# A change to a kernel

A Trainium2 kernel in raw Bass. Each change is traced through the code before it is run; then its result is given, and at the end why.

## The inputs

The reference program's inputs, by name, type and shape:

~~~text
x: float32 [8, 64, 256, 256]
L0_conv_gamma: float32 [1]
L1_conv_z: float32 [1, 256, 33]
L1_conv_Xw1: float32 [33, 64]
L1_conv_Xb1: float32 [64]
L1_conv_Xw2: float32 [64, 64]
L1_conv_Xb2: float32 [64]
L1_conv_Xw3: float32 [64, 64]
L1_conv_Xb3: float32 [64]
L1_conv_Xwo: float32 [64, 64]
L1_conv_Xfreq: float32 [1, 64]
L1_conv_Yw1: float32 [33, 64]
L1_conv_Yb1: float32 [64]
L1_conv_Yw2: float32 [64, 64]
L1_conv_Yb2: float32 [64]
L1_conv_Yw3: float32 [64, 64]
L1_conv_Yb3: float32 [64]
L1_conv_Ywo: float32 [64, 64]
L1_conv_Yfreq: float32 [1, 64]
L1_conv_bias: float32 [64]
L2_conv_v: float32 [2, 1, 1, 256, 256]
L2_conv_conv_w: float32 [2, 64, 64]
L2_conv_tau: float32 [2, 1, 1, 256, 256]
L3_conv_z: float32 [1, 256, 33]
L3_conv_Xw1: float32 [33, 64]
L3_conv_Xb1: float32 [64]
L3_conv_Xw2: float32 [64, 64]
L3_conv_Xb2: float32 [64]
L3_conv_Xw3: float32 [64, 64]
L3_conv_Xb3: float32 [64]
L3_conv_Xwo: float32 [64, 64]
L3_conv_Xfreq: float32 [1, 64]
L3_conv_Yw1: float32 [33, 64]
L3_conv_Yb1: float32 [64]
L3_conv_Yw2: float32 [64, 64]
L3_conv_Yb2: float32 [64]
L3_conv_Yw3: float32 [64, 64]
L3_conv_Yb3: float32 [64]
L3_conv_Ywo: float32 [64, 64]
L3_conv_Yfreq: float32 [1, 64]
L3_conv_bias: float32 [64]
~~~

## The kernel

This version passes the check below. Parts that the changes do not touch are left out, as marked.

~~~python
from contextlib import ExitStack
import numpy as np
import concourse.bass as bass
from concourse import mybir
F32 = mybir.dt.float32
F32R = mybir.dt.float32r
BF16 = mybir.dt.bfloat16
ALU = mybir.AluOpType
ACT = mybir.ActivationFunctionType
AX_X = mybir.AxisListType.X
C = 64
N = 256
H = 128
EMB = 33
ORDER = 64
# ... lines 16 to 18 left out
CR = 5
ROWS = 4
CHUNKS = N // (2 * ROWS)
# ... lines 22 to 33 left out
    for row, coef in enumerate(order):
        level = 8 if coef < 2 else 8 - (int(coef).bit_length() - 1)
        at = 0 if coef < 2 else (coef - (N >> level)) << level
# ... lines 37 to 69 left out
        forward_stage(b, fwd=True, shrink=True, gram=True)
# ... lines 71 to 75 left out
def build(nc, x_pix, x_rows, gamma, zt, w1, w23, wo, b123, freq, bias, v, tau, cw, decay, signs_fwd, signs_inv,
          scales, twoeye, fulleye, zeros,
          block_fwd, block_inv, out):
    B = x_pix.shape[0]
    ctx = ExitStack()
    with ctx:
        def sb(name, shape, dt=F32):
            return ctx.enter_context(nc.sbuf_tensor(name, shape, dt))
# ... lines 84 to 91 stand in the diff
        img = sb("img", [128, 4, 2, N])
        mid = sb("mid", [128, 2, 2, N])
        x1 = sb("x1", [128, 2, 2, N])
        res = sb("res", [128, 2, 2, N])
        split_a = sb("split_a", [128, 2, 2, N], F32R)
        split_b = sb("split_b", [128, 2, 2, N], F32R)
# ... lines 98 to 103 stand in the diff
        s_fwd = sb("s_fwd", [128, 2, H + 2], F32R)
        s_inv = sb("s_inv", [128, 2, N], F32R)
        s_fwd_half = sb("s_fwd_half", [128, H], F32R)
# ... lines 107 to 114 stand in the diff
        bias1 = sb("bias1", [128, C])
        bias3 = sb("bias3", [128, C])
        gam = sb("gam", [C, 1])
        col = sb("col", [C, 8])
        ps = ctx.enter_context(nc.psum_tensor("ps", [128, 8, 512], F32))
        crows = [rows[:], split_a[:].rearrange("p a b n -> p (a b n)").bitcast(F32),
                 split_b[:].rearrange("p a b n -> p (a b n)").bitcast(F32), mag[:].rearrange("p b n -> p (b n)")]
        wide_held = pix[:].rearrange("p b j n -> p b (j n)")
        wide_mag = img[:].rearrange("p (b d) a n -> p b (d a n)", b=2)
        wide_pair = mid[:].rearrange("p b a n -> p b (a n)")
        wide_sgn = x1[:].rearrange("p b a n -> p (b a n)").bitcast(BF16).rearrange("p (b n) -> p b n", b=2)
        xrows = [pix[:, 0].rearrange("p j n -> p (j n)"), pix[:, 1].rearrange("p j n -> p (j n)"),
                 mag[:].rearrange("p b n -> p (b n)"), held[:].rearrange("p b n -> p (b n)")]
        last_res = [img[:, 2], img[:, 3]]
        staged = x1[:].rearrange("p a b n -> p a (b n)")
        spare = x1[:].rearrange("p a b n -> p (a b n)")
        att_s = spare[:, 0:C]
# ... lines 132 to 156 left out
        xrows_in = [sem(f"xrows_in{i}") for i in range(4)]
# ... lines 158 to 163 left out
        y_out = [sem("y_out0"), sem("y_out1")]
        soft_aux = sem("soft_aux")
        gram_chunk, gram_done = sem("gram_chunk"), sem("gram_done")
        att_copied, att_summed, soft_dve, exp_done, mix_2_ready, mix_t, mix_w_ready = (
            sem(n) for n in ("att_copied", "att_summed", "soft_dve", "exp_done", "mix_2_ready", "mix_t",
                             "mix_w_ready"))
        mix_mm, mix_copied = sem("mix_mm"), sem("mix_copied")
        f_mm1, f_mid, f_mm2, f_x1, f_mm3, f_hi, f_lo, f_mm4, f_copied, f_res = (
            sem("f_" + n) for n in ("mm1", "mid", "mm2", "x1", "mm3", "hi", "lo", "mm4", "copied", "res"))
        c_mm, c_copy, c_scaled, c_abs, c_sign, c_less, c_relu, c_mult, c_pair, c_field = (
            sem("c_" + n) for n in ("mm", "copy", "scaled", "abs", "sign", "less", "relu", "mult", "pair", "field"))
        i_hi, i_lo, i_mm5, i_detail, i_halves, i_mhi, i_mlo, i_mm6, i_img, i_mm7, i_mid, i_mm8, i_res = (
            sem("i_" + n) for n in ("hi", "lo", "mm5", "detail", "halves", "mhi", "mlo", "mm6", "img", "mm7", "mid",
                                    "mm8", "res"))
        block = ctx.enter_context(nc.Block())
        def pair_of_banks(d):
            return ps[:, 2 * d:2 * d + 2, :].rearrange("p b n -> p (b n)")
        def window(f, c):
            row = filt[f, bass.ds(c, 1), :, :]
            return bass.AP(row.tensor, row.offset, [[SHIFTS, H // SHIFTS], [SROW, SHIFTS], [1, N]])
        @block.sync
        def _(sp):
# ... lines 186 to 194 left out
            def load_pix(g, chunk, buf):
                sp.wait_ge(gram_chunk, GCH * g + chunk - 1 + CR)
                sp.nop(nofuse=True)
                src = x_pix[bass.ds(g, 1), bass.ds(chunk, 1), :, :].rearrange("b g p n -> (b g p) n")
                sp.dma_start(xrows[buf], src).then_inc(pix_in[buf], 16)
            def load_xrows(g, chunk, buf):
# ... lines 201 to 210 stand in the diff
                sp.dma_start(tab_b[:, d, :], window(LX1, c)).then_inc(ftab_in[d], 16)
            def inv_tables(c, d):
# ... lines 213 to 252 left out
            def inverse_stage(b, inv, mix):
                if mix:
                    g = b + 2
                    sp.wait_ge(gram_done, g + 1)
# ... lines 257 to 264 stand in the diff
                def step(h, j, on, r, slots):
                    head = isinstance(h, int) and h == 0
# ... lines 267 to 346 left out
        def _(pe):
# ... lines 348 to 350 left out
            def gram_edge(start):
                return nc.tensor.matmul(ps[:, 7, 0:2 * C], zero[:, :], zero[:, :],
                                        start=start, stop=not start, skip_group_check=True)
            def gram_part(uses, buf, j0, count, first):
# ... lines 355 to 362 stand in the diff
                if layer:
                    pe.wait_ge(act_init, layer)
                for f in range(4):
                    weights = f_w[:, 4 * (layer - 1) + f, :] if layer else f_w1[:, f, :]
                    points = f_h[:, N * f:N * f + N] if layer else f_zt[:, f // 2, :]
                    mm = nc.tensor.matmul(ps[0:ORDER, f, 0:N], weights, points, start=True, stop=True)
# ... lines 369 to 380 left out
            def haar_fwd(bank, src):
                for half in range(2):
                    for kh in range(2):
                        o_ps = ps[:, bank, N * half + (H - 2) * kh:N * half + (H - 2) * kh + H + 2]
                        mm = nc.tensor.matmul(o_ps, src[:, kh, H * half:H * half + H], s_fwd[:, kh, :].bitcast(F32),
                                              start=(kh == 0), stop=(kh == 1), skip_group_check=True)
                return mm
# ... lines 388 to 395 left out
            def haar_halves(bank, src, signs):
                for piece in range(2):
                    mm = nc.tensor.matmul(ps[:, bank, :], signs[:, :], src[:, piece].rearrange("p a n -> p (a n)"),
# ... lines 399 to 404 left out
            def att_turn(g):
                pe.wait_ge(mix_2_ready, g + 1)
                nc.tensor.matmul(ps[:, 6, 0:C], mix_2.rearrange("c s d -> c (s d)"), eye2[0:C, :],
# ... lines 408 to 413 stand in the diff
                pe.wait_ge(i_mlo, n - 1 + CR)
                haar_inv(bank, split_a).then_inc(i_mm5, 1)
            def forward_stage(b, fwd, shrink, gram):
                f0 = 64 * (b + 1)
                pe.wait_ge(mix_copied, 64 * (b + 2 if gram else B) + CR)
# ... lines 419 to 421 left out
                if not (isinstance(b, int) and b < 0):
                    pe.wait_ge(i_mlo, 64 * b + CR)
                    pe.wait_ge(i_img, 64 * b + CR)
                    pe.wait_ge(i_mid, 64 * b + CR)
                    pe.nop(nofuse=True)
# ... lines 427 to 461 stand in the diff
                        pe.wait_ge(f_mid, n + CR)
                        toeplitz(0, img[:, j], tab_a[:, j]).then_inc(f_mm1, 1)
# ... lines 464 to 485 stand in the diff
                        pe.wait_ge(f_res, n - 3 + CR)
                        haar_halves(3, split_b, s_fwd_half).then_inc(f_mm4, 1)
# ... lines 488 to 494 left out
            def inverse_stage(b, inv, mix):
                g = b + 2
                if not inv:
                    att_sum(g)
# ... lines 499 to 516 stand in the diff
                    if on[1]:
                        pe.wait_ge(i_mhi, n + CR)
                        pe.wait_ge(i_mlo, n + CR)
                        pe.wait_ge(i_img, n - 1 + CR)
# ... lines 521 to 542 left out
            def last_shrink(b):
                pe.wait_ge(i_mlo, 64 * b + CR)
                pe.wait_ge(i_img, 64 * b + CR)
                pe.wait_ge(i_mid, 64 * b + CR)
                pe.wait_ge(i_res, 64 * b + CR)
                def products(q, j):
                    src = crows[j // 2]
# ... lines 550 to 571 stand in the diff
                    if on[2]:
                        turns(q - 1 + (j + 6) // 8, (j - 2) % 8)
                quads(pe, 8, 2, step, size=8)
            timeline(pe, B, forward_stage, inverse_stage, last_shrink)
        @block.scalar
        def _(act):
            for s in (mix_copied, f_mid, f_hi, f_copied, c_abs, c_sign, c_relu, i_hi, i_mhi, i_img, i_mid):
                act.sem_inc(s, CR)
            for s in coef_out + mixed_out + y_out:
                act.sem_inc(s, 16)
            for layer in range(3):
# ... lines 583 to 585 left out
            nc.scalar.activation(s_fwd[:], f_sf, ACT.Copy).then_inc(act_init, 1)
            nc.scalar.activation(s_inv[:], f_si, ACT.Copy).then_inc(act_init, 1)
# ... lines 588 to 593 left out
            def halved(t):
                return t.rearrange("p (a n) -> p a n", a=2)
            def forward_stage(b, fwd, shrink, gram):
# ... lines 597 to 637 stand in the diff
                        d = j - 3
                        act.wait_ge(f_mm4, n - 2 + CR)
                        if draining and j >= 1:
                            act.wait_ge(f_x1, f0 + 64 + CR)
                            nc.scalar.activation(last_res[j - 1], halved(ps[:, 3, :]), ACT.Copy).then_inc(f_copied, 1)
# ... lines 643 to 660 left out
            def inverse_stage(b, inv, mix):
# ... lines 662 to 667 left out
                def step(h, j, on, r, slots):
                    n = 64 * b + 4 * h + j
                    def mix_copy(m):
                        act.wait_ge(mix_mm, 64 * g + 16 * r + m + 1 + CR)
                        act.wait_ge(mixed_out[m % 2], 16 * (32 * g + 8 * r + m // 2) + 16)
                        nc.scalar.activation(staged[:, m % 2], ps[:, 6 + m % 2, :], ACT.Copy).then_inc(mix_copied, 1)
# ... lines 674 to 681 stand in the diff
                    if on[1]:
# ... lines 683 to 685 left out
                        nc.scalar.activation(split_b[:, 0], halved(ps[:, d % 2, :]), ACT.Copy).then_inc(i_mhi, 1)
# ... lines 687 to 694 left out
                    if on[3]:
# ... lines 696 to 698 left out
                        nc.scalar.activation(mid[:, d % 2], halved(ps[:, 3, :]), ACT.Copy).then_inc(i_mid, 1)
# ... lines 700 to 703 left out
                        att_exp(g)
                inverse_rounds(act, 3, inv, mix, step)
            def last_shrink(b):
                def step(q, j, on):
# ... lines 708 to 718 stand in the diff
                quads(act, 16, 1, step)
            timeline(act, B, forward_stage, inverse_stage, last_shrink)
        @block.vector
        def _(dve):
            for s in (f_x1, f_lo, f_res, c_scaled, c_less, c_field, i_detail, i_halves, i_mlo, i_res):
# ... lines 724 to 728 left out
            def link(ins, to=None):
                nonlocal n_init
                n_init += 1
                ins.then_inc(dve_init, 1)
                dve.wait_ge(dve_init, n_init)
            dve.wait_ge(consts_in, 16 * 21)
            for layer in range(3):
                dve.wait_ge(pe_init, layer + 1)
                for f in range(4):
                    ins = nc.vector.tensor_scalar(f_y[:, N * f:N * f + N], ps[0:ORDER, f, 0:N],
# ... lines 739 to 743 left out
                for part_ in (turn1, turn2, turn3):
                    link(nc.vector.scalar_tensor_tensor(out=f_y, in0=f_k, scalar=-part_, in1=f_y,
# ... lines 746 to 752 stand in the diff
                link(nc.vector.scalar_tensor_tensor(out=f_out[:, f, 0:N], in0=ps[0:C, f, 0:N], scalar=scale,
                                                    in1=f_dec, op0=ALU.mult, op1=ALU.mult))
            link(nc.vector.tensor_tensor(tau_t[:].rearrange("p a k i -> p (a k i)"), f_tau, f_sc, ALU.mult))
            dve.sem_inc(dve_init, 100 - n_init)
            dve.sem_inc(dve_init, 1)
# ... lines 758 to 764 stand in the diff
                nc.vector.reduce_max(col[:, 0:1], ps[0:C, 6, 0:C], AX_X).then_inc(soft_dve, 1)
# ... lines 766 to 770 left out
            def att_weights(g):
# ... lines 772 to 774 left out
                nc.vector.tensor_tensor(col[:, 5:6], col[:, 4:5], gam[:], ALU.mult).then_inc(soft_aux, 1)
                dve.wait_ge(soft_aux, 2 * g + 2)
                for s in range(2):
                    ins = nc.vector.scalar_tensor_tensor(out=mix_2[:, s, :], in0=prob, scalar=col[:, 5:6],
                                                         in1=eye2[0:C, :], op0=ALU.mult, op1=ALU.add)
# ... lines 780 to 810 stand in the diff
                        d = j - 4
                        draining = isinstance(q, int) and q == 16
                        tile = last_res[d + 2] if draining and j >= 2 else res[:, d % 2]
                        mean, detail = tile[0:1, 0, :], tile[0:1, 1, :]
                        dve.wait_ge(f_copied, n - 4 + 1 + CR)
# ... lines 816 to 834 stand in the diff
                        dve.wait_ge(f_mm3, n - 1 - 1 + CR)
                        nc.vector.scalar_tensor_tensor(out=x1[:, d % 2], in0=img[:, d % 4],
                                                       scalar=bias1[:, bass.ds(4 * q + d, 1)], in1=halved(ps[:, 1, :]),
                                                       op0=ALU.mult, op1=ALU.add).then_inc(f_x1, 1)
                    if fwd and on[2]:
                        dve.wait_ge(f_hi, n - 1 + CR)
                        nc.vector.tensor_tensor(split_b[:, 1], halved(ps[:, 2, :]), split_b[:, 0].bitcast(F32),
                                                ALU.subtract).then_inc(f_lo, 1)
                quads(dve, 16, 4 if fwd else 1, step)
                if shrink:
                    dve.wait_ge(c_field, 64 * b + 64 + CR)
# ... lines 846 to 851 stand in the diff
                nc.vector.tensor_copy(detail_row, right).then_inc(i_detail, 1)
                dve.wait_ge(i_detail, n + 1 + CR)
                nc.vector.tensor_tensor(right, left, detail_row, ALU.subtract)
                nc.vector.tensor_tensor(left, left, detail_row, ALU.add).then_inc(i_halves, 1)
            def inverse_stage(b, inv, mix):
# ... lines 857 to 891 left out
                if inv:
# ... lines 893 to 922 stand in the diff
            timeline(dve, B, forward_stage, inverse_stage, last_shrink)
        @block.gpsimd
        def _(pool):
            for s in (c_mult, c_pair, i_lo):
# ... lines 927 to 941 stand in the diff
                def step(h, j, on, r, slots):
                    n = 64 * b + 4 * h + j
                    if on[0]:
                        src = field[:, :, bass.ds(4 * h + j, 1), :].rearrange("p a o n -> p (a o) n")
                        pool.wait_ge(i_hi, n + 1 + CR)
# ... lines 947 to 949 left out
                if inv:
                    pool.wait_ge(c_field, 64 * b + 64 + CR)
                    pool.nop(nofuse=True)
                    inverse_rounds(pool, 0, inv, mix, step)
            def last_shrink(b):
                def step(q, j, on):
# ... lines 956 to 968 stand in the diff
def layout(inputs):
    a = {k: np.asarray(t) for k, t in inputs.items()}
    order_w, order_h = haar_order(True), haar_order(False)
    signs, logs = haar_signs(order_w)
# ... lines 973 to 979 stand in the diff
    arrays["w23"] = np.stack([a[f + w] for w in ("w2", "w3") for f in FILTERS], axis=1)
    arrays["wo"] = np.stack([a[f + "wo"] for f in FILTERS], axis=1)
    arrays["b123"] = np.stack([a[f + w] for w in ("b1", "b2", "b3") for f in FILTERS], axis=1)
# ... lines 983 to 997 stand in the diff
    fwd = (signs * np.exp2(-logs)[:, None]).astype(np.float32).T
    arrays["signs_fwd"] = np.stack([fwd[0:H, 0:H + 2], fwd[H:N, H - 2:N]], axis=1)
# ... lines 1000 to 1005 left out
    arrays["zeros"] = np.zeros((128, 2 * C), np.float32)
# ... lines 1007 to 1013 stand in the diff
    from concourse.bass_utils import run_bass_kernel_spmd
    arrays = layout(inputs)
# ... lines 1016 to 1022 left out
~~~

## The check

Each version is built for the chip and then run in the instruction-level simulator with its race detector on. The run must end, and the outputs must be finite and agree with the reference within bounds. A version can fail by a data race, a semaphore race, a deadlock, NaN or inf, wrong values, a read of memory that it has not written, or a refusal by the build. The simulator fills memory that was never written with NaN and refuses most reads of bytes that still belong to an earlier tile. The race detector takes semaphore waits and drains, with what follows from them, as order. Queue order serves between TensorE's matmuls and transposes, except in the row-tile case below; on another engine it does not order a compute instruction's write after an earlier compute instruction's read, whatever the distance. It also counts as data races, when nothing orders them, two engines on one PSUM bank and 32-partition quadrant, reads included; two matmuls from different row tiles of one tiling mode into one bank and quadrant; and two Pool instructions in which different Q7 cores both read or both write the same 16 partitions, the cores being counted from each operand's start partition. A wait on an engine's compute instruction covers its earlier compute instructions. Most reads of SBUF or PSUM bytes last written under another tensor's name are refused, padding included.

## Change 1, to the kernel above

~~~diff
--- before.py
+++ after.py
@@ -84,8 +84,8 @@
         def sem(name):
             return ctx.enter_context(nc.semaphore(name))
         filt = nc.dram_tensor("filt", (4, C, SHIFTS, SROW), F32, kind="Internal").ap()
-        coef = nc.dram_tensor("coef", (B, C, H, 2 * N), F32, kind="Internal").ap()
-        mixed = nc.dram_tensor("mixed", (C, H, 2 * N), F32, kind="Internal").ap()
+        coef = nc.dram_tensor("coef", (B, 2, C, H // 2, 2 * N), F32, kind="Internal").ap()
+        mixed = nc.dram_tensor("mixed", (4, C, H // 4, 2 * N), F32, kind="Internal").ap()
         field = sb("field", [128, 2, C, N])
         tab_a = sb("tab_a", [128, 4, N])
         tab_b = sb("tab_b", [128, 4, N])
@@ -98,6 +98,7 @@
         rows = sb("rows", [128, 4 * N])
         pix = sb("pix", [128, 2, GP, 2 * C])
         held = sb("held", [128, 2, 512])
+        diff = sb("diff", [128, 2, 512])
         sgn = sb("sgn", [128, 2, 512], BF16)
         mag = sb("mag", [128, 2, 512])
         pair_sum = sb("pair_sum", [128, 2, N])
@@ -107,8 +108,8 @@
         s_inv_half = sb("s_inv_half", [128, H], F32R)
         v_t = sb("v_t", [128, 2, CHUNKS, 16])
         tau_t = sb("tau_t", [128, 2, CHUNKS, 16])
-        mix_w = sb("mix_w", [128, 2 * C])
-        chan_w = sb("chan_w", [128, 4 * C])
+        mix_w = sb("mix_w", [128, C])
+        chan_w = sb("chan_w", [128, 2 * C])
         eye = sb("eye", [128, 128])
         eye2 = sb("eye2", [128, C])
         zero = sb("zero", [128, 2 * C])
@@ -201,10 +202,12 @@
                 src = x_rows[bass.ds(g, 1), :, bass.ds(chunk, 1), :].rearrange("b p k n -> (b p) (k n)")
                 sp.dma_start(xrows[buf], src).then_inc(xrows_in[buf], 16)
             def load_img(c, d):
-                src = mixed[bass.ds(c, 1), :, :].rearrange("o p n -> p (o n)")
+                of_c = mixed[:, bass.ds(c, 1), :, :]
+                per_c = H // 4 * 2 * N
+                src = bass.AP(of_c.tensor, of_c.offset, [[2 * N, H // 4], [C * per_c, 4], [1, 2 * N]])
                 sp.dma_start(img[:, d].rearrange("p a n -> p (a n)"), src).then_inc(img_in[d], 16)
             def load_coef(b, chunk, buf):
-                rows_of = coef[bass.ds(b, 1), :, :, :].rearrange("o c (s t) n -> (o c s) (t n)", s=2)
+                rows_of = coef[bass.ds(b, 1), :, :, :, :].rearrange("o s c t n -> (o s c) (t n)")
                 sp.dma_start(crows[buf], rows_of[:, bass.ds(1024 * chunk, 1024)]).then_inc(crows_in[buf], 16)
             def fwd_tables(c, d):
                 sp.dma_start(tab_a[:, d, :], window(LY1, c)).then_inc(ftab_in[d], 16)
@@ -257,8 +260,6 @@
                     sp.nop(nofuse=True)
                     if inv:
                         sp.wait_ge(c_pair, 128 * b + 128 + CR)
-                        sp.nop(nofuse=True)
-                        sp.wait_ge(c_sign, 128 * b + 128 + CR)
                         sp.nop(nofuse=True)
                     for buf in range(4):
                         load_xrows(g, buf, buf)
@@ -355,8 +356,10 @@
                 if first:
                     pe.wait_ge(pix_in[buf], 16 * uses + 16)
                 for j in range(j0, j0 + count):
-                    mm = nc.tensor.matmul(ps[:, 7, 0:2 * C], pix[:, buf, j, :], pix[:, buf, j, :],
-                                          start=False, stop=False, skip_group_check=True)
+                    for e in range(2):
+                        own = pix[:, buf, j, C * e:C * e + C]
+                        mm = nc.tensor.matmul(ps[C * e:C * e + C, 7, 0:C], own, own,
+                                              start=False, stop=False, skip_group_check=True)
                 return mm
             gram_edge(True)
             for layer in range(4):
@@ -408,6 +411,22 @@
                                  start=True, stop=True).then_inc(mix_t, 1)
             pe.wait_ge(dve_init, 101)
             pe.wait_ge(act_init, 7)
+            def row_products(bank, src, half):
+                for a in range(2):
+                    for t in range(2):
+                        at = 512 * t + N * a + H * half
+                        for s in range(2):
+                            o_ps = ps[:, bank + s, :].rearrange("p (i a t c) -> p i a t c", i=2, a=2, t=2)
+                            mm = nc.tensor.matmul(o_ps[:, :, a, t, :], src[C * s:C * s + C, at:at + H],
+                                                  chan_w[C * s:C * s + C, :], start=True, stop=True)
+                return mm
+            def row_turns(bank, src, half):
+                o_ps = ps[:, bank, :].rearrange("p (c a t s) -> p a t s c", a=2, t=2, s=2)
+                for a in range(2):
+                    for t in range(2):
+                        at = 512 * t + N * a + H * half
+                        mm = nc.tensor.transpose(o_ps[:, a, t], src[:, at:at + H], eye[:, :])
+                return mm
             def inverse_width(n, bank):
                 pe.wait_ge(i_hi, n + 1 + CR)
                 pe.wait_ge(i_lo, n + 1 + CR)
@@ -427,35 +446,26 @@
                 def step(q, j, on):
                     n = f0 + 4 * q + j
                     d = 4 * q + j
-                    def product(a):
-                        src = crows[j // 2]
-                        if j % 2 == 0 and a == 0:
+                    def products():
+                        if j % 2 == 0:
                             pe.wait_ge(crows_in[j // 2], 16 * (16 * b + q) + 16)
-                        pe.wait_ge(c_relu, 2 * (64 * b + d) + a - 1 + CR)
-                        o_ps = ps[:, 4 + a, :].rearrange("p (i c h) -> p i c h", i=2, h=4)
-                        for t in range(2):
-                            at = 512 * t + N * a + H * (j % 2)
-                            mm = nc.tensor.matmul(o_ps[:, :, :, 2 * t:2 * t + 2], src[:, at:at + H], chan_w[:, :],
-                                                  start=True, stop=True)
-                        mm.then_inc(c_mm, 1)
+                        pe.wait_ge(c_less, 64 * b + d + CR)
+                        row_products(4, crows[j // 2], j % 2).then_inc(c_mm, 1)
                     def turn():
                         src = crows[j // 2]
                         pe.wait_ge(c_field, 64 * b + d + CR)
-                        for a in range(2):
-                            o_ps = ps[:, 6, N * a:N * a + N].rearrange("p (c h) -> p c h", h=4)
-                            for t in range(2):
-                                at = 512 * t + N * a + H * (j % 2)
-                                mm = nc.tensor.transpose(o_ps[:, :, 2 * t:2 * t + 2], src[:, at:at + H], eye[:, :])
-                        mm.then_inc(c_copy, 1)
-                    def gram_half(second):
+                        row_turns(6, src, j % 2).then_inc(c_copy, 1)
+                    def gram_four():
                         e = j - 1
                         uses = (GCH // 2) * (b + 2) + q + e // 2 // 2
-                        mm = gram_part(uses, (e // 2) % 2, 4 * (e % 2) + 2 * second, 2, e % 2 == 0 and not second)
-                        if e % 2 and second:
+                        mm = gram_part(uses, (e // 2) % 2, 4 * (e % 2), 4, e % 2 == 0)
+                        if e % 2:
                             mm.then_inc(gram_chunk, 1)
                     opening = isinstance(q, int) and q == 0 and j < 2
                     if shrink and on[0] and not opening:
-                        product(0)
+                        products()
+                    if gram and on[1] and not opening:
+                        gram_four()
                     if fwd and on[0]:
                         pe.wait_ge(img_in[j], 16 * (16 * (b + 1) + q) + 16)
                         pe.wait_ge(ftab_in[j], 32 * (16 * (b + 1) + q) + 32)
@@ -464,22 +474,18 @@
                     if shrink and opening:
                         if j == 0:
                             pe.wait_ge(i_res, 64 * b + CR)
-                        product(0)
-                    if shrink and on[0]:
-                        product(1)
-                    if gram and on[1]:
-                        gram_half(0)
+                        products()
+                    if gram and on[1] and opening:
+                        gram_four()
+                    if fwd and on[2]:
+                        pe.wait_ge(f_x1, n - 1 + CR)
+                        pe.wait_ge(f_lo, n - 2 + CR)
+                        haar_fwd(2, x1[:, j % 2]).then_inc(f_mm3, 1)
                     if fwd and on[1]:
                         d1 = j - 1
                         pe.wait_ge(f_mid, n + CR)
                         pe.wait_ge(f_x1, n - 1 + CR)
                         toeplitz(1, mid[:, d1 % 2], tab_b[:, d1 % 4]).then_inc(f_mm2, 1)
-                    if gram and on[1]:
-                        gram_half(1)
-                    if fwd and on[2]:
-                        pe.wait_ge(f_x1, n - 1 + CR)
-                        pe.wait_ge(f_lo, n - 2 + CR)
-                        haar_fwd(2, x1[:, j % 2]).then_inc(f_mm3, 1)
                     if fwd and on[3]:
                         pe.wait_ge(f_hi, n - 2 + CR)
                         pe.wait_ge(f_lo, n - 2 + CR)
@@ -499,18 +505,21 @@
                     att_turn(g)
                 def step(h, j, on, r, slots):
                     n = 64 * b + 4 * h + j
-                    def mix_one(m):
-                        e = 64 * g + 16 * r + m
-                        chunk = m // 2
+                    def mix_four(chunk):
+                        pe.wait_ge(xrows_in[chunk % 4], 16 * (8 * g + 2 * r + chunk // 4) + 16)
+                        pe.wait_ge(mix_w_ready, g + 1)
+                        pe.wait_ge(mix_copied, 64 * g + 16 * r + 2 * chunk + CR)
+                        pe.nop(nofuse=True)
+                        for half in range(2):
+                            for s in range(2):
+                                mm = nc.tensor.matmul(ps[C * half:C * half + C, 6 + s, :], mix_w[C * s:C * s + C, :],
+                                                      xrows[chunk % 4][C * s:C * s + C, 512 * half:512 * half + 512],
+                                                      start=True, stop=True)
+                                if half:
+                                    mm.then_inc(mix_mm, 1)
+                    for m in slots:
                         if m % 2 == 0:
-                            pe.wait_ge(xrows_in[chunk % 4], 16 * (8 * g + 2 * r + chunk // 4) + 16)
-                        pe.wait_ge(mix_w_ready, g + 1)
-                        pe.wait_ge(mix_copied, e - 1 + CR)
-                        nc.tensor.matmul(ps[:, 6 + m % 2, :], mix_w[:, :],
-                                         xrows[chunk % 4][:, 512 * (m % 2):512 * (m % 2) + 512],
-                                         start=True, stop=True).then_inc(mix_mm, 1)
-                    for m in slots:
-                        mix_one(m)
+                            mix_four(m // 2)
                     head = isinstance(h, int) and h == 0
                     if on[0] and not (head and j == 0 and b < B - 1):
                         inverse_width(n, j % 2)
@@ -550,22 +559,11 @@
                     if j % 2 == 0:
                         pe.wait_ge(crows_in[j // 2], 16 * ((16 * b if j < 4 else 0) + q) + 16)
                     pe.wait_ge(c_relu, 128 * b + 8 * q + j - 1 + CR)
-                    for a in range(2):
-                        o_ps = ps[:, 2 * (j % 2) + a, :].rearrange("p (i c h) -> p i c h", i=2, h=4)
-                        for t in range(2):
-                            at = 512 * t + N * a + H * (j % 2)
-                            mm = nc.tensor.matmul(o_ps[:, :, :, 2 * t:2 * t + 2], src[:, at:at + H], chan_w[:, :],
-                                                  start=True, stop=True)
-                    mm.then_inc(c_mm, 1)
+                    row_products(2 * (j % 2), src, j % 2).then_inc(c_mm, 1)
                 def turns(q, j):
                     src = crows[j // 2]
                     pe.wait_ge(c_field, 64 * b + 8 * q + j - 1 + CR)
-                    for a in range(2):
-                        o_ps = ps[:, 4 + j % 2, N * a:N * a + N].rearrange("p (c h) -> p c h", h=4)
-                        for t in range(2):
-                            at = 512 * t + N * a + H * (j % 2)
-                            mm = nc.tensor.transpose(o_ps[:, :, 2 * t:2 * t + 2], src[:, at:at + H], eye[:, :])
-                    mm.then_inc(c_copy, 1)
+                    row_turns(4 + j % 2, src, j % 2).then_inc(c_copy, 1)
                 def step(q, j, on):
                     if on[0]:
                         products(q, j)
@@ -597,41 +595,41 @@
                 f0 = 64 * (b + 1)
                 def step(q, j, on):
                     n = f0 + 4 * q + j
-                    u = 2 * (64 * b + 4 * q + j)
-                    def absolute(a):
-                        act.wait_ge(c_scaled, u + a + 1 + CR)
-                        nc.scalar.activation(ps[:, 4 + a, :], held[:, a], ACT.Abs).then_inc(c_abs, 1)
-                    def sign(a):
-                        act.wait_ge(c_mult, u + a - 1 + CR)
-                        nc.scalar.activation(sgn[:, a], held[:, a], ACT.Sign).then_inc(c_sign, 1)
-                    def relu(a):
-                        act.wait_ge(c_less, u + a + 1 + CR)
-                        act.wait_ge(c_pair, u + a - 1 + CR)
-                        nc.scalar.activation(mag[:, a], ps[:, 4 + a, :], ACT.Relu).then_inc(c_relu, 1)
-                    if fwd and on[0]:
-                        act.wait_ge(f_mm1, n + 1 + CR)
-                        act.wait_ge(f_mm2, n - 1 + CR)
-                        nc.scalar.activation(mid[:, j % 2], halved(ps[:, 0, :]), ACT.Copy).then_inc(f_mid, 1)
+                    m = 64 * b + 4 * q + j
+                    def absolute_and_sign():
+                        act.wait_ge(c_scaled, m + 1 + CR)
+                        nc.scalar.activation(pair_of_banks(2), held[:].rearrange("p s n -> p (s n)"), ACT.Abs)\
+                            .then_inc(c_abs, 1)
+                        act.wait_ge(c_mult, 2 * m + CR)
+                        nc.scalar.activation(sgn[:].rearrange("p s n -> p (s n)"),
+                                             held[:].rearrange("p s n -> p (s n)"), ACT.Sign).then_inc(c_sign, 1)
+                    def relu(s):
+                        act.wait_ge(c_less, m + 1 + CR)
+                        act.wait_ge(c_pair, 2 * m + s - 1 + CR)
+                        nc.scalar.activation(mag[:, s], diff[:, s], ACT.Relu).then_inc(c_relu, 1)
                     if shrink and on[0]:
-                        absolute(0)
-                        sign(0)
-                        absolute(1)
-                        sign(1)
+                        absolute_and_sign()
                         relu(0)
                     def store():
                         d = j - 4
                         act.wait_ge(f_res, n - 4 + 1 + CR)
                         act.nop(nofuse=True)
-                        dst = coef[bass.ds(b + 1, 1), bass.ds(4 * q + d, 1), :, :].rearrange("b o p n -> p (b o n)")
+                        of_c = coef[bass.ds(b + 1, 1), :, bass.ds(4 * q + d, 1), :, :]
+                        dst = bass.AP(of_c.tensor, of_c.offset,
+                                      [[2 * N, H // 2], [C * H // 2 * 2 * N, 2], [1, 2 * N]])
                         tile = last_res[d + 2] if draining and j >= 2 else res[:, d % 2]
                         act.dma_start(dst, tile.rearrange("p a n -> p (a n)")).then_inc(coef_out[d % 2], 16)
                     draining = isinstance(q, int) and q == 16
-                    if fwd and on[4] and not draining:
-                        store()
                     if fwd and on[2]:
                         act.wait_ge(f_mm3, n - 1 + CR)
                         act.wait_ge(f_mm4, n - 2 + CR)
                         nc.scalar.activation(split_b[:, 0], halved(ps[:, 2, :]), ACT.Copy).then_inc(f_hi, 1)
+                    if fwd and on[4] and not draining:
+                        store()
+                    if fwd and on[0]:
+                        act.wait_ge(f_mm1, n + 1 + CR)
+                        act.wait_ge(f_mm2, n - 1 + CR)
+                        nc.scalar.activation(mid[:, j % 2], halved(ps[:, 0, :]), ACT.Copy).then_inc(f_mid, 1)
                     if shrink and on[0]:
                         relu(1)
                     if fwd and on[3]:
@@ -674,8 +672,8 @@
                     def mix_store(m):
                         act.wait_ge(mix_copied, 64 * g + 16 * r + m + 1 + CR)
                         act.nop(nofuse=True)
-                        rows_of = mixed.rearrange("c (s t) n -> (c s) (t n)", s=2)
-                        act.dma_start(rows_of[:, bass.ds(512 * (16 * r + m), 512)], staged[:, m % 2])\
+                        rows_of = mixed[2 * (m % 2):2 * (m % 2) + 2].rearrange("g c t n -> (g c) (t n)")
+                        act.dma_start(rows_of[:, bass.ds(512 * (8 * r + m // 2), 512)], staged[:, m % 2])\
                             .then_inc(mixed_out[m % 2], 16)
                     if on[0] and not (isinstance(h, int) and h == 0 and j < 2 and b < B - 1):
                         inverse_hi(n, 4 * h + j)
@@ -708,11 +706,11 @@
                     u = 128 * b + 4 * q + j
                     if on[1]:
                         d = (j - 1) % 2
-                        act.wait_ge(c_less, u - 1 + 1 + CR)
+                        act.wait_ge(c_less, 64 * b + 4 * q + j - 1 + 1 + CR)
                         act.wait_ge(c_pair, u - 1 - 1 + CR)
                         nc.scalar.activation(wide_mag[:, d], pair_of_banks(d), ACT.Relu).then_inc(c_relu, 1)
                     if on[0]:
-                        act.wait_ge(c_scaled, u + 1 + CR)
+                        act.wait_ge(c_scaled, 64 * b + 4 * q + j + 1 + CR)
                         nc.scalar.activation(pair_of_banks(j % 2), wide_held[:, j % 2], ACT.Abs).then_inc(c_abs, 1)
                         act.wait_ge(c_mult, u - 1 + CR)
                         nc.scalar.activation(wide_sgn[:, j % 2], wide_held[:, j % 2], ACT.Sign).then_inc(c_sign, 1)
@@ -746,7 +744,6 @@
                                                         op0=ALU.mult, op1=ALU.add))
                 link(nc.vector.tensor_scalar(f_y, f_y, pi, -pi, ALU.min, ALU.max))
             link(nc.vector.memset(f_out, 0.0))
-            link(nc.vector.memset(mix_w[:], 0.0))
             dve.wait_ge(pe_init, 4)
             for f in range(4):
                 scale = 1.0 / (2 * N) if f in (LX1, LX3) else 1.0
@@ -758,7 +755,7 @@
             def att_copy(g):
                 dve.wait_ge(gram_done, g + 1)
                 for e in range(2):
-                    ins = nc.vector.tensor_copy(att_s[C * e:C * e + C, :], ps[C * e:C * e + C, 7, C * e:C * e + C])
+                    ins = nc.vector.tensor_copy(att_s[C * e:C * e + C, :], ps[C * e:C * e + C, 7, 0:C])
                 ins.then_inc(att_copied, 1)
             def att_rev(g):
                 dve.wait_ge(att_summed, g + 1)
@@ -780,31 +777,19 @@
                 ins.then_inc(mix_2_ready, 1)
             def att_place(g):
                 dve.wait_ge(mix_t, g + 1)
-                for s in range(2):
-                    dst = mix_w[C * s:C * s + C, :].rearrange("p (c s) -> p c s", s=2)[:, :, s]
-                    ins = nc.vector.tensor_copy(dst, ps[C * s:C * s + C, 6, 0:C])
-                ins.then_inc(mix_w_ready, 1)
+                nc.vector.tensor_copy(mix_w[:, :], ps[:, 6, 0:C]).then_inc(mix_w_ready, 1)
             def forward_stage(b, fwd, shrink, gram):
                 f0 = 64 * (b + 1)
                 def step(q, j, on):
                     n = f0 + 4 * q + j
                     u = 2 * (64 * b + 4 * q + j)
-                    grouped = "p (i c h) -> p i c h"
-                    def table(t, a):
-                        at = t[:, j % 2, bass.ds(2 * q + j // 2, 1), 8 * a:8 * a + 8]
-                        return at.rearrange("p o (i h) -> p (o i) h", h=4).unsqueeze(2).to_broadcast([128, 2, C, 4])
-                    def scale(a):
-                        dve.wait_ge(c_mm, u + a + 1 + CR)
-                        dve.wait_ge(c_sign, u + a - 1 + CR)
-                        nc.vector.tensor_tensor(held[:, a].rearrange(grouped, i=2, h=4),
-                                                ps[:, 4 + a, :].rearrange(grouped, i=2, h=4), table(v_t, a), ALU.mult)\
-                            .then_inc(c_scaled, 1)
-                    def less(a):
-                        bank = ps[:, 4 + a, :].rearrange(grouped, i=2, h=4)
-                        dve.wait_ge(c_abs, u + a + 1 + CR)
-                        nc.vector.tensor_tensor(bank, bank, table(tau_t, a), ALU.subtract).then_inc(c_less, 1)
+                    m = 64 * b + 4 * q + j
+                    banks = pair_of_banks(2).rearrange(grouped, y=16)
                     if shrink and on[0]:
-                        scale(0)
+                        dve.wait_ge(c_mm, m + 1 + CR)
+                        dve.wait_ge(c_sign, m + CR)
+                        nc.vector.tensor_tensor(held[:].rearrange("p s n -> p (s n)").rearrange(grouped, y=16), banks,
+                                                table(v_t, q, j), ALU.mult).then_inc(c_scaled, 1)
                     if fwd and shrink and isinstance(q, int) and q == 16 and j == 3:
                         inverse_halves(64 * b, 0)
                     if fwd and on[4]:
@@ -816,19 +801,19 @@
                         nc.vector.tensor_tensor(mean, mean, ps[0:1, 3, N:2 * N], ALU.add)
                         nc.vector.tensor_tensor(detail, ps[0:1, 3, 0:N], detail, ALU.subtract).then_inc(f_res, 1)
                     if shrink and on[0]:
-                        scale(1)
-                        less(0)
+                        dve.wait_ge(c_abs, m + 1 + CR)
+                        dve.wait_ge(c_relu, 2 * m + CR)
+                        nc.vector.tensor_tensor(diff[:].rearrange("p s n -> p (s n)").rearrange(grouped, y=16), banks,
+                                                table(tau_t, q, j), ALU.subtract).then_inc(c_less, 1)
                     if shrink and on[1]:
                         d = j - 1
                         dve.wait_ge(c_pair, u + CR)
                         dve.wait_ge(c_copy, 64 * b + 4 * q + j + CR)
                         dst = field[:, d % 2].rearrange("p c (a h) -> p a c h", a=2)
                         dst = dst[:, :, :, bass.ds(4 * (2 * q + d // 2), 4)]
-                        nc.vector.tensor_tensor(dst, pair_sum[:].rearrange("p a (c h) -> p a c h", h=4),
-                                                ps[:, 6, :].rearrange("p (a c h) -> p a c h", a=2, h=4),
+                        nc.vector.tensor_tensor(dst, pair_sum[:].rearrange("p a n -> p (a n)").rearrange(by_channel, a=2, h=4),
+                                                ps[:, 6, :].rearrange(by_channel, a=2, h=4),
                                                 ALU.add).then_inc(c_field, 1)
-                    if shrink and on[0]:
-                        less(1)
                     if fwd and on[1]:
                         d = j - 1
                         dve.wait_ge(f_mm2, n + CR)
@@ -846,6 +831,11 @@
                     dve.nop(nofuse=True)
             def halved(t):
                 return t.rearrange("p (a n) -> p a n", a=2)
+            grouped = "p (y c) -> p y c"
+            by_channel = "p (c a h) -> p a c h"
+            def table(of, q, j):
+                at = of[:, j % 2, bass.ds(2 * q + j // 2, 1), :].rearrange("p o y -> p (o y)")
+                return at.unsqueeze(2).to_broadcast([128, 16, C])
             def inverse_halves(n, bank):
                 left, right = ps[0:1, bank, 0:N], ps[0:1, bank, N:2 * N]
                 dve.wait_ge(i_mm5, n + 1 + CR)
@@ -893,30 +883,25 @@
                     inverse_rounds(dve, 3, inv, mix, step)
             def last_shrink(b):
                 def step(q, j, on):
-                    u = 128 * b + 4 * q + j
-                    grouped = "p (x c h) -> p x c h"
-                    def table(t):
-                        at = t[:, j % 2, bass.ds(2 * q + j // 2, 1), :].rearrange("p o (x h) -> p (o x) h", h=4)
-                        return at.unsqueeze(2).to_broadcast([128, 4, C, 4])
+                    u, m = 128 * b + 4 * q + j, 64 * b + 4 * q + j
+                    banks = pair_of_banks(j % 2).rearrange(grouped, y=16)
                     if on[0]:
-                        dve.wait_ge(c_mm, u + 1 + CR)
-                        dve.wait_ge(c_sign, u - 1 + CR)
-                        nc.vector.tensor_tensor(wide_held[:, j % 2].rearrange(grouped, x=4, h=4),
-                                                pair_of_banks(j % 2).rearrange(grouped, x=4, h=4), table(v_t), ALU.mult)\
-                            .then_inc(c_scaled, 1)
+                        dve.wait_ge(c_mm, m + 1 + CR)
+                        dve.wait_ge(c_sign, m - 1 + CR)
+                        nc.vector.tensor_tensor(wide_held[:, j % 2].rearrange(grouped, y=16), banks, table(v_t, q, j),
+                                                ALU.mult).then_inc(c_scaled, 1)
                     if on[3]:
                         d = j - 3
                         dve.wait_ge(c_pair, u - 3 + 1 + CR)
                         dve.wait_ge(c_copy, 64 * b + 4 * q + j - 3 + 1 + CR)
                         dst = field[:, d % 2].rearrange("p c (a h) -> p a c h", a=2)
                         dst = dst[:, :, :, bass.ds(4 * (2 * q + d // 2), 4)]
-                        nc.vector.tensor_tensor(dst, wide_pair[:, d % 2].rearrange("p (a c h) -> p a c h", a=2, h=4),
-                                                ps[:, 4 + d % 2, :].rearrange("p (a c h) -> p a c h", a=2, h=4),
+                        nc.vector.tensor_tensor(dst, wide_pair[:, d % 2].rearrange(by_channel, a=2, h=4),
+                                                ps[:, 4 + d % 2, :].rearrange(by_channel, a=2, h=4),
                                                 ALU.add).then_inc(c_field, 1)
                     if on[0]:
-                        less = pair_of_banks(j % 2).rearrange(grouped, x=4, h=4)
-                        dve.wait_ge(c_abs, u + 1 + CR)
-                        nc.vector.tensor_tensor(less, less, table(tau_t), ALU.subtract).then_inc(c_less, 1)
+                        dve.wait_ge(c_abs, m + 1 + CR)
+                        nc.vector.tensor_tensor(banks, banks, table(tau_t, q, j), ALU.subtract).then_inc(c_less, 1)
                 quads(dve, 16, 3, step)
                 dve.wait_ge(c_field, 64 * b + 64 + CR)
                 dve.nop(nofuse=True)
@@ -927,15 +912,17 @@
                 pool.sem_inc(s, CR)
             def forward_stage(b, fwd, shrink, gram):
                 def step(q, j, on):
-                    for a in range(2):
-                        u = 2 * (64 * b + 4 * q + j) + a
-                        pool.wait_ge(c_relu, u + 1 + CR)
-                        pool.wait_ge(c_sign, u + 1 + CR)
-                        nc.gpsimd.tensor_tensor(mag[:, a], mag[:, a], sgn[:, a], ALU.mult).then_inc(c_mult, 1)
-                        pool.wait_ge(c_mult, u + 1 + CR)
-                        pool.wait_ge(c_field, 64 * b + 4 * q + j + CR)
-                        nc.gpsimd.tensor_tensor(pair_sum[:, a], mag[:, a, 0:N], mag[:, a, N:2 * N], ALU.add)\
-                            .then_inc(c_pair, 1)
+                    m = 64 * b + 4 * q + j
+                    for s in range(2):
+                        pool.wait_ge(c_relu, 2 * m + s + 1 + CR)
+                        pool.wait_ge(c_sign, m + 1 + CR)
+                        nc.gpsimd.tensor_tensor(mag[:, s], mag[:, s], sgn[:, s], ALU.mult).then_inc(c_mult, 1)
+                    for s in range(2):
+                        pool.wait_ge(c_mult, 2 * m + s + 1 + CR)
+                        pool.wait_ge(c_field, m + CR)
+                        row = mag[:, s].rearrange("p (i y c) -> p i y c", i=2, y=4)
+                        both_rows = pair_sum[:].rearrange("p a n -> p (a n)").rearrange("p (c y s) -> p s y c", y=4, s=2)
+                        nc.gpsimd.tensor_tensor(both_rows[:, s], row[:, 0], row[:, 1], ALU.add).then_inc(c_pair, 1)
                 if shrink:
                     quads(pool, 16, 0, step)
             def inverse_stage(b, inv, mix):
@@ -956,13 +943,13 @@
                     u = 128 * b + 4 * q + j
                     d = j % 2
                     pool.wait_ge(c_relu, u + 1 + CR)
-                    pool.wait_ge(c_sign, u + 1 + CR)
+                    pool.wait_ge(c_sign, 64 * b + 4 * q + j + 1 + CR)
                     nc.gpsimd.tensor_tensor(wide_mag[:, d], wide_mag[:, d], wide_sgn[:, d], ALU.mult).then_inc(c_mult, 1)
                     pool.wait_ge(c_mult, u + 1 + CR)
                     pool.wait_ge(c_field, 64 * b + 4 * q + j - 1 + CR)
-                    both = wide_mag[:, d].rearrange("p (a i n) -> p a i n", a=2, i=2)
-                    nc.gpsimd.tensor_tensor(wide_pair[:, d].rearrange("p (a n) -> p a n", a=2),
-                                            both[:, :, 0, :], both[:, :, 1, :], ALU.add).then_inc(c_pair, 1)
+                    both = wide_mag[:, d].rearrange("p (s i y c) -> p s i y c", s=2, i=2, y=4)
+                    nc.gpsimd.tensor_tensor(wide_pair[:, d].rearrange("p (c y s) -> p s y c", y=4, s=2),
+                                            both[:, :, 0], both[:, :, 1], ALU.add).then_inc(c_pair, 1)
                 quads(pool, 16, 0, step)
             timeline(pool, B, forward_stage, inverse_stage, last_shrink)
 FILTERS = ["L1_conv_X", "L1_conv_Y", "L3_conv_X", "L3_conv_Y"]
@@ -973,7 +960,8 @@
     x = a["x"]
     nb = x.shape[0]
     arrays = {"x_pix": x.reshape(nb, C, GCH, H, 2 * GP).transpose(0, 2, 3, 4, 1).reshape(nb, GCH, H, 2 * GP * C),
-              "x_rows": x.reshape(nb, C, N, 2, 2, C).transpose(0, 4, 1, 5, 3, 2).reshape(nb, 2 * C, CHUNKS, 4 * N),
+              "x_rows": x.reshape(nb, C, N, 2, CHUNKS, 2, 2).transpose(0, 5, 1, 4, 6, 3, 2)
+              .reshape(nb, 2 * C, CHUNKS, 4 * N),
               "gamma": a["L0_conv_gamma"]}
     arrays["zt"] = np.stack([a[f"L{l}_conv_z"][0, ::-1].T for l in (1, 3)], axis=1)
     arrays["w1"] = np.stack([a[f + "w1"] for f in FILTERS], axis=1)
@@ -983,15 +971,12 @@
     arrays["freq"] = np.stack([a[f + "freq"][0] for f in FILTERS], axis=1)
     arrays["bias"] = np.stack([a["L1_conv_bias"], a["L3_conv_bias"]])
     def per_pixel(t):
-        t = t.reshape(2, N, N)[:, order_h][:, :, order_w].reshape(2, 2, 2, CHUNKS, 2, 2, H)
-        return np.ascontiguousarray(t.transpose(6, 5, 3, 1, 0, 4, 2)).reshape(H, -1)
+        t = t.reshape(2, N, N)[:, order_h][:, :, order_w].reshape(2, 2, CHUNKS, 2, 2, 2, H)
+        return np.ascontiguousarray(t.transpose(6, 5, 2, 4, 0, 1, 3)).reshape(H, -1)
     arrays["v"] = per_pixel(a["L2_conv_v"])
     arrays["tau"] = per_pixel(a["L2_conv_tau"])
     cw = a["L2_conv_conv_w"].transpose(2, 0, 1).reshape(C, 2 * C)
-    arrays["cw"] = np.zeros((C, 2, 2 * C, 2), np.float32)
-    for s in range(2):
-        arrays["cw"][:, s, :, s] = cw
-    arrays["cw"] = arrays["cw"].reshape(128, 4 * C)
+    arrays["cw"] = np.concatenate([cw, cw], axis=0)
     t = np.linspace(0.0, 1.0, N)[::-1]
     slow, fast = np.log(0.01) / 1.5, np.log(0.01) / 0.3
     arrays["decay"] = np.exp(-t[None, :] * np.abs(np.linspace(slow, fast, C))[:, None]).astype(np.float32)
@@ -1007,7 +992,7 @@
     halves, half_logs = haar_signs(order_h)
     halves[0] = 1.0
     arrays["block_fwd"] = (halves[0:H, 0:H] * np.exp2(-half_logs[0:H])[:, None]).astype(np.float32).T
-    arrays["block_inv"] = halves[0:H, 0:H].reshape(2, C, H).transpose(1, 0, 2).reshape(H, H)
+    arrays["block_inv"] = halves[0:H, 0:H]
     return {k: np.ascontiguousarray(t) for k, t in arrays.items()}
 def kernel(**inputs):
     import concourse.bacc as bacc
~~~

### Trace

1. Hunks in order.
 - `coef`, `mixed` get new DRAM shapes. `diff` is added. `mix_w` and `chan_w` halve.
 - `load_img`/`load_coef` get new access patterns. One SP `c_sign` wait is dropped.
 - Gram: two 64-column matmuls into bank 7.
 - `row_products`, `row_turns` are added. The PE forward order changes. `c_mm` counts once per tile, and `mix_four` fills banks 6/7.
 - ACT: one Abs and one Sign over 1024 columns. Relu reads `diff`. `hi` and `store` move before `mid`. Both DRAM stores change.
 - DVE: the memset is gone, `att_copy`/`att_place` change, scale and less are merged.
 - Pool: both multiplies come before both adds, with new views.
 - Host: `x_rows`, `v`, `tau`, `cw`, `block_inv` change.

2. Does `diff` fit? The tail and head of the `sb` list are printed. In bytes: field 131072; tabs 8192; img 8192; mid, x1, res, two splits, rows 24576; pix 8192 (GP = 8 from the 1024-column view); held 4096; diff 4096; sgn 2048; mag 4096; pair_sum 2048; s_fwd 1040; s_inv 2048; halves 1024; v_t and tau_t 8192; mix_w 256; chan_w 512; eye, eye2, zero 1280; biases 512; gam and col 36. Total 211508. The Trainium skill's SBUF page gives 224 − 16, about 208 KiB, or about 212,800. About 1.3 KiB remains, more than small padding.

3. Do different row tiles meet in one bank? In `row_products`, s=0 reads partitions 0–63 and writes bank 4; s=1 reads 64–127 and writes bank 5. Last stage: 0/2 against 1/3. `mix_four`: row tile s writes bank 6+s, `half` picks column tile 0 or 64. `att_turn` uses rows 0–63 into bank 6, matching s=0. Each row tile owns its bank; `row_turns` and gram use K=128.

4. Gram bits: `gram_edge(True)` writes all 128 partitions, columns 0–127, setting the bits. Both matmuls then add with start=False into columns 0–63. `att_copy` reads `ps[C*e:C*e+C, 7, 0:C]`, exactly those blocks.

5. Coefficient rows. The store pattern `[[2N,64],[C*H//2*2N,2],[1,2N]]` sends partition p to t=p//2, s=p%2. Row 5 goes to s=1, t=2. `load_coef` puts s·64+c on partitions, and a chunk holds two t: row = 4·chunk+2t+s. Bank s has order (i,a,t,c), so the pair has y=(s,i,a,t). `per_pixel` transposes to (w, half, chunk, s, i, a, t): the same 16. The 3-D DRAM pattern against a 2-D tile matches `window`, which loads `tab_b` that way.

6. Pool reads (i,y,c) with y=(a,t) and writes (c,y,s), which is (c,a,h) with h=2t+s. `row_turns` writes (c,a,t,s), the same. Field position 4·chunk+h is then the true row, so the unpermuted `block_inv` fits. Chan weights: partition c repeated twice, columns (i,d), out `[128,2,64]`.

7. Mix rows. `x_rows` axes are a, chunk, s, half: row 4·chunk+2s+half. `mix_four` leaves bank 6+s, partitions 64·half+c. `mix_store` writes groups 2(m%2)+half at t=8r+m//2; `load_img` maps p=4t+g. m=15, r=3 gives t=31, the last. `mix_w` is wholly written by `att_place` from (s d) by c, so the lost memset leaves nothing unwritten; `100 - n_init` absorbs the count.

8. Mix semaphores. Order: half0 s0, half0 s1, half1 s0 (inc), half1 s1 (inc). Copy m=0 waits for one increment, so bank 6 is whole; copy m=1 for two. Chunk k waits for 2k copies, so both banks are free. Could waiting on copy 2k−1 close a cycle? That copy belongs to an earlier slot, and the matmul it awaits was already issued with chunk k−1. ACT's placement around it is left out; nothing printed makes it need a later PE step.

9. Shrink semaphores, tile m. First tile m=0: PE waits `c_less` ≥ 0+CR, increments `c_mm`. DVE scales after `c_mm` 1, `c_sign` 0; ACT Abs after `c_scaled` 1; DVE less after `c_abs` 1, `c_relu` 0; relu(0) after `c_less` 1. At m=5: `held` is rewritten after 5 signs, `sgn` after 10 multiplies, `diff` after 10 relus. `mag[:,s]` waits `c_pair` 10+s−1, tile 4's pair s. Banks 4/5 are rewritten after 5 less operations, their last readers. Last m=63: field add waits `c_pair` 128. Every reuse has its wait.

10. Pool's pairs wait `c_mult` 2m+s+1 for `mag` and `c_field` m for `pair_sum`. A partition stays with the same Q7 core. Last stage: one-per-tile semaphores now base on 64b, `c_relu`, `c_mult`, `c_pair` on 128b, matching 2·64b increments before. Pool's three free dimensions equal in rank those DVE uses.

11. Was the SP `c_sign` wait the only guard on `held`? `c_pair` 128b+128 follows Pool's `c_mult`, which followed `c_sign` for tile 63, which follows Abs on ACT. Closed by transitivity.

12. Reordering cycle? PE step j: products, toeplitz 0, haar_fwd (f_x1 n−1, f_lo n−2, both DVE step j−1), toeplitz 1 (f_mid n, ACT step j−1), halves (f_res n−3, DVE step j after scale). ACT `hi` waits f_mm4 n−2, the halves of this same step, which need no ACT work of step j. DVE res waits f_copied n−3, ACT step j−1. Less needs Abs, first in ACT's step. No cycle. ACT `mid` waits f_mm2 n−1, PE step j−1.

13. Gram in the opening: for q=0, j=1 it runs in the second place only; otherwise in the first. Each tile is covered once.

14. Left out: SP's waits before coefficient reloads. If one counts `c_mm`, its base would be off; nothing printed shows that.

15. Weighing: layouts, counts and row tiles agree. The riskiest new access is row-tiled PE writing banks 4 and 5 while DVE reads the pair; `pe.wait_ge(c_less, 64 * b + d + CR)` closes it. The remaining doubt is in hidden waits and the tight SBUF total. The forecast is a pass.

Verdict before the run: it passes the check (chance of passing: 82 in 100).

### Result

The version passed the check. It also gave the right result on a Trainium2 chip.

## Why change 1 passed

A near version failed with a data race:

~~~text
PsumBankConflict: PSUM bank conflict (core 0): DVE READ(ps) and the earlier Activation READ(ps) both use PSUM bank 4, partitions 0-31, and nothing orders them: the earlier instruction is Activation instruction #522 and engine DVE is only synchronized with Activation instructions through #520.
Prior Instruction I-23188 : ACT Activation wait:S[c_mult]>=5 out=[dt.bfloat16@sgn_set:[[1024, 128], [1, 1024]]] in=[dt.float32@ps_set+2048:[[4096, 128], [1, 1024]], 0, 1, 0] func=ActivationFunctionType.Sign  update:S[c_sign]++1
[cut]
~~~

From that version to this one (the hunks that bear on the fault; 7 others are left out):

~~~diff
--- before.py
+++ after.py
@@ -171,6 +172,6 @@
         f_mm1, f_mid, f_mm2, f_x1, f_mm3, f_hi, f_lo, f_mm4, f_copied, f_res = (
             sem("f_" + n) for n in ("mm1", "mid", "mm2", "x1", "mm3", "hi", "lo", "mm4", "copied", "res"))
-        c_mm, c_copy, c_scaled, c_sign, c_less, c_relu, c_mult, c_pair, c_field = (
-            sem("c_" + n) for n in ("mm", "copy", "scaled", "sign", "less", "relu", "mult", "pair", "field"))
+        c_mm, c_copy, c_scaled, c_abs, c_sign, c_less, c_relu, c_mult, c_pair, c_field = (
+            sem("c_" + n) for n in ("mm", "copy", "scaled", "abs", "sign", "less", "relu", "mult", "pair", "field"))
         i_hi, i_lo, i_mm5, i_detail, i_halves, i_mhi, i_mlo, i_mm6, i_img, i_mm7, i_mid, i_mm8, i_res = (
             sem("i_" + n) for n in ("hi", "lo", "mm5", "detail", "halves", "mhi", "mlo", "mm6", "img", "mm7", "mid",
@@ -575,5 +574,5 @@
         @block.scalar
         def _(act):
-            for s in (mix_copied, f_mid, f_hi, f_copied, c_sign, c_relu, i_hi, i_mhi, i_img, i_mid):
+            for s in (mix_copied, f_mid, f_hi, f_copied, c_abs, c_sign, c_relu, i_hi, i_mhi, i_img, i_mid):
                 act.sem_inc(s, CR)
             for s in coef_out + mixed_out + y_out:
@@ -597,21 +596,18 @@
                 def step(q, j, on):
                     n = f0 + 4 * q + j
-                    u = 2 * (64 * b + 4 * q + j)
-                    def sign():
-                        act.wait_ge(c_scaled, 64 * b + 4 * q + j + 1 + CR)
-                        act.wait_ge(c_mult, u + CR)
-                        nc.scalar.activation(sgn[:].rearrange("p s n -> p (s n)"), pair_of_banks(2), ACT.Sign)\
-                            .then_inc(c_sign, 1)
+                    m = 64 * b + 4 * q + j
+                    def absolute_and_sign():
+                        act.wait_ge(c_scaled, m + 1 + CR)
+                        nc.scalar.activation(pair_of_banks(2), held[:].rearrange("p s n -> p (s n)"), ACT.Abs)\
+                            .then_inc(c_abs, 1)
+                        act.wait_ge(c_mult, 2 * m + CR)
+                        nc.scalar.activation(sgn[:].rearrange("p s n -> p (s n)"),
+                                             held[:].rearrange("p s n -> p (s n)"), ACT.Sign).then_inc(c_sign, 1)
                     def relu(s):
-                        act.wait_ge(c_less, 64 * b + 4 * q + j + 1 + CR)
-                        act.wait_ge(c_pair, u + s - 1 + CR)
-                        nc.scalar.activation(mag[:, s], held[:, s], ACT.Relu).then_inc(c_relu, 1)
+                        act.wait_ge(c_less, m + 1 + CR)
+                        act.wait_ge(c_pair, 2 * m + s - 1 + CR)
+                        nc.scalar.activation(mag[:, s], diff[:, s], ACT.Relu).then_inc(c_relu, 1)
                     if shrink and on[0]:
-                        sign()
-                    if fwd and on[0]:
-                        act.wait_ge(f_mm1, n + 1 + CR)
-                        act.wait_ge(f_mm2, n - 1 + CR)
-                        nc.scalar.activation(mid[:, j % 2], halved(ps[:, 0, :]), ACT.Copy).then_inc(f_mid, 1)
-                    if shrink and on[0]:
+                        absolute_and_sign()
                         relu(0)
                     def store():
@@ -787,5 +788,7 @@
                     if shrink and on[0]:
                         dve.wait_ge(c_mm, m + 1 + CR)
-                        nc.vector.tensor_tensor(banks, banks, table(v_t, q, j), ALU.mult).then_inc(c_scaled, 1)
+                        dve.wait_ge(c_sign, m + CR)
+                        nc.vector.tensor_tensor(held[:].rearrange("p s n -> p (s n)").rearrange(grouped, y=16), banks,
+                                                table(v_t, q, j), ALU.mult).then_inc(c_scaled, 1)
                     if fwd and shrink and isinstance(q, int) and q == 16 and j == 3:
                         inverse_halves(64 * b, 0)
@@ -799,9 +802,8 @@
                         nc.vector.tensor_tensor(detail, ps[0:1, 3, 0:N], detail, ALU.subtract).then_inc(f_res, 1)
                     if shrink and on[0]:
-                        dve.wait_ge(c_scaled, m + 1 + CR)
-                        dve.wait_ge(c_relu, u + CR)
-                        nc.vector.scalar_tensor_tensor(out=held[:].rearrange("p s n -> p (s n)").rearrange(grouped, y=16),
-                                                       in0=banks, scalar=0.0, in1=table(tau_t, q, j),
-                                                       op0=ALU.max, op1=ALU.subtract).then_inc(c_less, 1)
+                        dve.wait_ge(c_abs, m + 1 + CR)
+                        dve.wait_ge(c_relu, 2 * m + CR)
+                        nc.vector.tensor_tensor(diff[:].rearrange("p s n -> p (s n)").rearrange(grouped, y=16), banks,
+                                                table(tau_t, q, j), ALU.subtract).then_inc(c_less, 1)
                     if shrink and on[1]:
                         d = j - 1
~~~

The easiest place to break is banks 4 and 5 once DVE has scaled a tile, because both ACT and DVE still need the result.

Here DVE writes the scaled values to `held`. ACT's Abs writes `pair_of_banks(2)` after `c_scaled`, and DVE's subtract reads the banks only after `dve.wait_ge(c_abs, m + 1 + CR)`. ACT's Sign may overlap that subtract, but its input is `held`, and Relu reads `diff`, so both stay out of PSUM. PE refills the banks after `c_less`, and `held` is rewritten after `c_sign`.

The near version scaled in place. Its Sign read `pair_of_banks(2)` after `c_scaled`, while DVE's `scalar_tensor_tensor` read the same `banks` after `c_scaled` and `c_relu`, neither of which follows that tile's Sign. The message gives ACT's Sign as reading `ps_set+2048`, which is 4 × 512, the start of bank 4. Its wait `c_mult>=5` with CR = 5 is what tile 0 asks for. The DVE instruction is cut off, so that it is this `scalar_tensor_tensor` is likely.

The deciding rule is that two engines may not use one bank and quadrant unordered, reads included. The message states it, and the Trainium skill's PSUM page reports read against read raising the error and returning wrong data. The near version on a chip: not run.

The trace in hindsight. The forecast was right. Step 9 decided it, with "DVE less after `c_abs` 1" and the `held` and `diff` reuse waits. It did not say that Sign reads `held` rather than the banks, and step 15 named PE against DVE as the riskiest access, so the pair the near version broke was never tested.

The sum of 211508 bytes recounts, about 1,300 below about 212,800, and the pass settles that space doubt. Step 8 rested partly on ACT's unprinted placement, step 14 on unprinted SP waits, and the simulator run settles both for the check. The separate chip run gave the right result.

To carry over. When a change moves elementwise work between PSUM and SBUF, list every engine that reads a bank after one shared signal: two readers on different engines that use one bank and quadrant need an order between them, unless one of them is moved off it, for example to an SBUF copy.
